# Moving layer 0's row gathers on the scalar queue to column copies by the scalar and vector engines, with new PSUM bank assignments and a split final pair of edge groups

A Trainium2 kernel in raw Bass, reviewed for correctness before it was run.

## The reference

~~~python
import numpy as np
import jax
import jax.numpy as jnp
def _softmax(x, axis=-1):
    return jax.nn.softmax(x, axis=axis)
def _gelu(x):
    return jax.nn.gelu(x, approximate=True)
def _silu(x):
    return jax.nn.silu(x)
def _sigmoid(x):
    return jax.nn.sigmoid(x)
def _layernorm(x, axis=-1, eps=1e-05):
    m = jnp.mean(x, axis=axis, keepdims=True)
    v = jnp.var(x, axis=axis, keepdims=True)
    return (x - m) / jnp.sqrt(v + eps)
def _scatter_add(tgt, idx, src, axis=0):
    return tgt.at[idx].add(src)
def _segment_sum(src, seg, n):
    return jax.ops.segment_sum(src, seg, n)
kernel_name = 'mk_gnn_resnorm_d1_gnn_r8_773186'
def setup_inputs(seed: int=0):
    np.random.seed(seed)
    _w = jnp.asarray
    def _rec_inputs():
        import jax
        import jax.numpy as jnp
        _gk = jax.random.key(seed)
        x = -0.000202 + 1 * jax.random.normal(jax.random.fold_in(_gk, 1), (6250, 128), jnp.float32)
        _s = jax.random.randint(jax.random.fold_in(_gk, 2), (50000,), 0, 6250, jnp.int32)
        _d = jax.random.randint(jax.random.fold_in(_gk, 3), (50000,), 0, 6250, jnp.int32)
        _loop = jnp.arange(6250, dtype=jnp.int32)
        src = jnp.concatenate([_s, _d, _loop])
        dst = jnp.concatenate([_d, _s, _loop])
        _o = jnp.argsort(dst, stable=True)
        src = src[_o]
        dst = dst[_o]
        edge_type_8 = jax.random.randint(jax.random.fold_in(_gk, 12), (106250,), 0, 8, jnp.int32)
        return (x, src, dst, edge_type_8)
    x, src, dst, edge_type_8 = _rec_inputs()
    def _L0_gnn_setup():
        import jax, jax.numpy as jnp
        import numpy as np
        N = 6250
        E = 200000
        D = 128
        R = 8
        L = 3
        def _rgcn_layer(x, src, dst, edge_type, W, W_root, b):
            n = x.shape[0]
            out = x @ W_root + b
            x_src = x[src]
            for r in range(R):
                mask = (edge_type == r).astype(x.dtype)
                agg = jax.ops.segment_sum(x_src * mask[:, None], dst, num_segments=n)
                cnt = jax.ops.segment_sum(mask, dst, num_segments=n)
                mean = agg / jnp.maximum(cnt, 1.0)[:, None]
                out = out + mean @ W[r]
            return out
        key = jax.random.key(seed)
        ks = jax.random.split(key, 6)
        x = jax.random.normal(ks[0], (N, D), dtype=jnp.float32)
        edge_index = jax.random.randint(ks[1], (2, E), 0, N)
        edge_type = jax.random.randint(ks[2], (E,), 0, R)
        scale = 1.0 / np.sqrt(D)
        Ws = jax.random.normal(ks[3], (L, R, D, D), dtype=jnp.float32) * scale
        W_roots = jax.random.normal(ks[4], (L, D, D), dtype=jnp.float32) * scale
        bs = jnp.zeros((L, D), dtype=jnp.float32)
        return {'x': x, 'edge_index': edge_index, 'edge_type': edge_type, 'Ws': Ws, 'W_roots': W_roots, 'bs': bs}
    _L0_gnn_all = _L0_gnn_setup()
    _L0_gnn_in = {k: v for k, v in _L0_gnn_all.items() if k in ('Ws', 'W_roots', 'bs')}
    del _L0_gnn_all
    return {'x': x, 'src': src, 'dst': dst, 'edge_type_8': edge_type_8, 'L0_gnn_Ws': _L0_gnn_in['Ws'], 'L0_gnn_W_roots': _L0_gnn_in['W_roots'], 'L0_gnn_bs': _L0_gnn_in['bs']}
def reference(x, src, dst, edge_type_8, L0_gnn_Ws, L0_gnn_W_roots, L0_gnn_bs):
    import jax
    import jax.numpy as jnp
    def _L0_gnn_ref(x, edge_index, edge_type, Ws, W_roots, bs):
        import jax, jax.numpy as jnp
        import numpy as np
        N = 6250
        E = 200000
        D = 128
        R = 8
        L = 3
        def _rgcn_layer(x, src, dst, edge_type, W, W_root, b):
            n = x.shape[0]
            out = x @ W_root + b
            x_src = x[src]
            for r in range(R):
                mask = (edge_type == r).astype(x.dtype)
                agg = jax.ops.segment_sum(x_src * mask[:, None], dst, num_segments=n)
                cnt = jax.ops.segment_sum(mask, dst, num_segments=n)
                mean = agg / jnp.maximum(cnt, 1.0)[:, None]
                out = out + mean @ W[r]
            return out
        src, dst = (edge_index[0], edge_index[1])
        h = x
        for i in range(L):
            h = _rgcn_layer(h, src, dst, edge_type, Ws[i], W_roots[i], bs[i])
            if i < L - 1:
                h = jax.nn.relu(h)
        return h
    edge_index = jnp.stack([src, dst])
    x = _layernorm(x + _L0_gnn_ref(x, edge_index, edge_type_8, L0_gnn_Ws, L0_gnn_W_roots, L0_gnn_bs), axis=-1)
    return x
_drawn_inputs = setup_inputs
def setup_inputs(seed=0):
    import zlib
    import numpy as np
    out = dict(_drawn_inputs(seed))
    spreads = {'L0_gnn_bs': (0.0, 0.1)}
    factors = {}
    for name, (base, spread) in spreads.items():
        noise = np.random.default_rng([zlib.crc32(name.encode()), seed]).standard_normal(out[name].shape)
        drawn = base * np.exp(spread * noise) if base else spread * noise
        out[name] = jnp.asarray(drawn.astype(out[name].dtype))
    for name, factor in factors.items():
        out[name] = (out[name] * factor).astype(out[name].dtype)
    return out
~~~

## The kernel before

This version passed the check below.

Parts that the change does not touch are left out, as marked.

~~~python
from contextlib import ExitStack
import concourse.bass as bass
from concourse import mybir
F32 = mybir.dt.float32
BF16 = mybir.dt.bfloat16
I32 = mybir.dt.int32
ALU = mybir.AluOpType
ACT = mybir.ActivationFunctionType
AX = mybir.AxisListType
N = 6250
E = 106250
D = 128
R = 8
L = 3
P = 128
EPS = 1e-5
RAW = -(-E // (P * P))
FULL = E // (P * P)
TAIL = (E - FULL * P * P) // P
REST = E - FULL * P * P - TAIL * P
CT = 16
GT = 4
G = 26
LOOKS = [0, 4, 8, 13, 17, 21, 26]
AHEAD = G // 2
PAIR = 2 * GT
NU = -(-E // (P * CT))
UNITS = 4
NU += -NU % UNITS
NT = NU * CT
assert NT % (G * GT) == 0
NQ = NT // GT
FREES = 2
LOADS = 8
SYNC_TILES = (14, 13)
SPACE = 24
COLUMNS = {"act": (GT - 2, (0, 6)), "dve": (GT - 3, (0, 11))}
TURN, LAND, USE = 2, 4, 8
WIN = 16
KEYS = R * WIN
BN = 8
CELLS = BN * R
BUCKETS = -(-N // BN)
NEAR = WIN // BN + 1
BWIN = 32
PARTS = 3
NO_TYPE = 2000
BLK = 512
NB = -(-N // BLK)
NS = -(-N // P)
TB = BLK // P
BANKS = 6
PER = NU // UNITS // NB
NTAIL = N - (NS - 1) * P
NPAD = N + WIN
GROUPS = [-AHEAD + lo - LOOKS[3] for lo in LOOKS[3:-1]]
GROUPS += [q for n in range(NQ // G + 1) for q in (n * G + lo for lo in LOOKS[:-1])]
STARTS = [q + AHEAD for q in GROUPS if q + AHEAD < NQ]
def spread(first, last, n):
    return [first + (last - first) * k // max(n - 1, 1) for k in range(n)]
def column_tiles(who, kind):
    t, (steps,) = COLUMNS[who][0], COLUMNS[who][1][kind:kind + 1]
    found = []
    while steps:
        first = len(found) * steps
        at = [first + k * steps * LOADS // P for k in range(P // LOADS)]
        if at[-1] + USE >= NQ - 1:
            break
        found.append(((at[-1] + USE) * GT + t, at))
    return found
def owners(kind):
    at = spread(16, NQ - 14, SYNC_TILES[1]) if kind else [14, 24] + spread(G + 2, NQ - 10, SYNC_TILES[0] - 2)
    owned = {q * GT + GT - 1: "sync" for q in at}
    if kind == 0:
        owned.update({q * GT + GT - 2: "act_rows" for q in range(G, NQ - 8, SPACE)})
    for who in COLUMNS:
        owned.update({tile: who for tile, _ in column_tiles(who, kind)})
    return owned
OWNERS = [owners(kind) for kind in range(2)]
BPAD = BUCKETS + BWIN
def rgcn(nc, x, src, dst, typ, Ws, Wr, bs, out, table):
    with ExitStack() as ctx:
        def sb(name, shape, dt):
            return ctx.enter_context(nc.sbuf_tensor(name, shape, dt))
        def sem(name):
            return ctx.enter_context(nc.semaphore(name))
        def pair(name):
            return [sem(f"{name}{i}") for i in range(2)]
        ident = sb("ident", [P, P], F32)
        ident_bf = sb("ident_bf", [P, P], BF16)
        zeros = sb("zeros", [P, P], BF16)
# ... lines 92 to 132 left out
        with ExitStack() as first:
            def sb_first(name, shape, dt):
                return first.enter_context(nc.sbuf_tensor(name, shape, dt))
# ... lines 136 to 144 left out
        with ExitStack() as early:
            def sb_early(name, shape, dt):
                return early.enter_context(nc.sbuf_tensor(name, shape, dt))
# ... lines 148 to 171 left out
        ps_a = [ctx.enter_context(nc.psum_tensor(f"ps_a{i}", [P, BLK], F32)) for i in range(2)]
        ps_o = [ctx.enter_context(nc.psum_tensor(f"ps_o{i}", [P, BLK], F32)) for i in range(2)]
        ps_r = [ctx.enter_context(nc.psum_tensor(f"ps_r{i}", [P, BLK], F32)) for i in range(2)]
        ps_c = ps_a + ps_o
        ps_w = [ctx.enter_context(nc.psum_tensor(f"ps_w{i}", [P, BLK], F32)) for i in range(2)]
# ... lines 177 to 203 left out
        cell_full = pair("cell_full")
        cell_free = pair("cell_free")
        turned_full = pair("turned_full")
        turned_free = pair("turned_free")
        windows_full = sem("windows_full")
        weights_full = pair("weights_full")
        weights_free = pair("weights_free")
        weights_step = sem("weights_step")
        h_ready = sem("h_ready")
# ... lines 213 to 215 left out
        sums_ready = [sem(f"sums_ready_{e}") for e in ("pe", "act")]
        rows_full = pair("rows_full")
        table_ready = sem("table_ready")
        src_cols_ready = sem("src_cols_ready")
        ring_free = [sem(f"ring_free{q}") for q in range(FREES)]
        sync_slot_free = sem("sync_slot_free")
        sync_pass_open = sem("sync_pass_open")
        sync_step = sem("sync_step")
        sync_idx_in = pair("sync_idx_in")
        sync_rows_in = pair("sync_rows_in")
        act_idx_in = pair("act_idx_in")
        act_rows_in = pair("act_rows_in")
        act_cols_ready = sem("act_cols_ready")
        act_cols_turned = sem("act_cols_turned")
        act_cols_in = sem("act_cols_in")
        dve_idx_in = pair("dve_idx_in")
        dve_cols_ready = sem("dve_cols_ready")
        dve_cols_turned = sem("dve_cols_turned")
        dve_cols_in = sem("dve_cols_in")
        table_ready_act = sem("table_ready_act")
        gathered = [sem(f"gathered{q}") for q in range(G)]
        block_full = [sem(f"block_full{i}") for i in range(BANKS)]
        block_free = [sem(f"block_free{i}") for i in range(BANKS)]
        oh_full = pair("oh_full")
        oh_free = pair("oh_free")
        a_full = pair("a_full")
        a_free = sem("a_free")
        sums_full = pair("sums_full")
        sums_free = pair("sums_free")
        added = sem("added")
        o_full = pair("o_full")
        o_free = pair("o_free")
        r_full_act = pair("r_full_act")
        r_full_dve = pair("r_full_dve")
        r_free = pair("r_free")
        stats_in = sem("stats_in")
# ... lines 252 to 256 left out
        def take(eng, credit):
            eng.wait_ge(credit, 1)
            eng.sem_inc(credit, -1)
        def load_value(eng, ap, lo, hi, why):
            _, v = nc.values_load_multi_w_load_instructions(
                ap, engines=[eng.engine], min_val=lo, max_val=hi, skip_runtime_bounds_check_because=why)
            return v
        def load_passes(eng):
            return load_value(eng, passes[0:1, 0:1], 1, BUCKETS + 1, "a span of nodes over the window")[0]
        def load_bases(eng, start, n):
            return load_value(eng, base_k[0:1, bass.ds(start, n)], 0, N, "the chip clamps them to N")
        def load_buckets(eng, start, n):
            return load_value(eng, bucket_k[0:1, bass.ds(start, n)], 0, BUCKETS,
                              "the chip clamps them to the number of buckets")
        def block_cols(n):
            return min(BLK, N - n * BLK)
        def tile_rows(n):
            return min(P, N - n * P)
        def blocks_of(n):
            return range(n * TB, min((n + 1) * TB, NS))
        banks = ps_r + ps_a + ps_o
        def turned_cols(who, n):
            return {"act": ps_w, "dve": ps_r}[who][n % 2][:, 0:P]
        block = ctx.enter_context(nc.Block())
        @block.sync
        def _(sp):
            cut = FULL * P * P
            sp.wait_ge(raw_cleared, 3)
            for raw, flat, landed in ((raw_dst, dst, dst_in), (raw_src, src, src_in), (raw_typ, typ, typ_in)):
# ... lines 286 to 292 left out
                if raw is raw_dst:
                    sp.dma_start(raw[TAIL:TAIL + 1, FULL, REST:P],
                                 flat[E - (P - REST):E].rearrange("(p e) -> p e", p=1)).then_inc(landed, 16)
                    for tile in range(TAIL + 1, NT - FULL * P):
                        sp.dma_start(raw[tile:tile + 1, FULL, :],
                                     flat[E - P:E].rearrange("(p e) -> p e", p=1)).then_inc(landed, 16)
            whole = (NS - 1) * P
# ... lines 300 to 313 left out
            for reg in idx_of + rows_of:
                sp.reg_mov(reg, 0)
            def row_numbers(tile, b):
                sp.reg_add(idx_of[b], idx_of[b], 16)
                sp.dma_start(row_idx[0:1, b, :], src[tile * P:(tile + 1) * P].rearrange("(o e) -> o e", o=1))\
                  .then_inc(sync_idx_in[b], 16)
            def gather_rows(source, kind):
                tiles = [i for i in range(NT) if OWNERS[kind].get(i) == "sync"]
                with sp.Fori(0, count_of):
                    take(sp, sync_pass_open)
                    row_numbers(tiles[0], 0)
                    for n, tile in enumerate(tiles):
# ... lines 326 to 330 left out
                        if n >= 2:
                            sp.wait_ge(sync_rows_in[b], rows_before)
                        sp.wait_ge(sync_idx_in[b], idx_now)
                        sp.sem_inc(sync_step, 1)
                        take(sp, sync_step)
                        if tile >= G * GT:
                            take(sp, sync_slot_free)
                        for e in range(0, P, LOADS):
                            node = load_value(sp, row_idx[0:1, b, e:e + LOADS], 0, N - 1,
                                              "the graph's edges join its nodes")
                            for j in range(LOADS):
                                sp.dma_start(ring[e + j:e + j + 1, q, t, :], source[bass.ds(node[j], 1), :])\
                                  .then_inc(sync_rows_in[b], 16)
                    rows_now = [sp.snap(reg) for reg in rows_of]
                    for b in range(2):
                        sp.wait_ge(sync_rows_in[b], rows_now[b])
                    sp.sem_inc(sync_step, 1)
                    take(sp, sync_step)
# ... lines 349 to 352 left out
            with sp.Fori(1, L) as layer:
                for n in range(NB):
# ... lines 355 to 359 left out
                    else:
                        sp.dma_start(table[lo:N, :], rows[0:cols, n * TB, :]).then_inc(table_in, 16)
                sp.wait_ge(table_in, layer * (16 * NB))
                sp.sem_inc(table_ready, 1)
# ... lines 364 to 370 left out
            for n in range(NB):
# ... lines 372 to 377 left out
                else:
                    sp.dma_start(out[lo:N, :], rows[0:cols, n * TB, :]).then_inc(out_in, 16)
            sp.wait_ge(out_in, 16 * NB)
        @block.gpsimd
        def _(pool):
            nc.gpsimd.memset(raw_typ[:, FULL, :], NO_TYPE).then_inc(raw_cleared, 1)
            nc.gpsimd.memset(raw_dst[:, FULL, :], 0).then_inc(raw_cleared, 1)
            nc.gpsimd.memset(raw_src[:, FULL, :], 0).then_inc(raw_cleared, 1)
            nc.gpsimd.memset(ident[:, :], 0.0).then_inc(const_step, 1)
            nc.gpsimd.memset(eps[:, :], EPS).then_inc(const_ready, 1)
            nc.gpsimd.memset(zeros[:, :], 0.0)
# ... lines 389 to 393 left out
            nc.gpsimd.affine_select(out=ident[:, :], in_=ident[:, :], compare_op=ALU.not_equal, fill=1.0,
                                    base=0, pattern=[[-1, P]], channel_multiplier=1).then_inc(const_ready, 1)
            def gather(source, kind):
                for q in range(NQ):
                    take(pool, ring_free[q % FREES])
# ... lines 399 to 417 left out
        def _(dve):
# ... lines 419 to 425 left out
            nc.vector.tensor_copy(ident_bf[:, :], ident[:, :])
            dve.wait_ge(dst_in, 16 * (4 + NT - FULL * P - TAIL - 1))
            nc.vector.tensor_reduce(low_i[:, :], raw_dst[:, :, :], AX.X, ALU.min)
            done(nc.vector.tensor_reduce(high[:, :], raw_dst[:, :, :], AX.X, ALU.max))
# ... lines 430 to 537 left out
            done(nc.vector.tensor_tensor(inv_parts[:, :, 2], inv_rest[:, :], inv_parts[:, :, 1], ALU.subtract))
            def next_windows(look):
                nc.vector.tensor_scalar(base_k[:, :], base_k[:, :], float(WIN), float(N), ALU.add, ALU.min)
                if look:
# ... lines 542 to 545 left out
            def which_bucket(lo, hi):
                tiles = (hi - lo) * GT
                nc.vector.tensor_tensor(
# ... lines 549 to 551 left out
                    .then_inc(weights_step, 1)
            def pick(r, tiles):
                take(dve, weights_full[r])
                take(dve, weights_step)
                nc.vector.tensor_tensor(
# ... lines 557 to 559 left out
                    .then_inc(weights_step, 1)
            def add_parts(r, tiles):
                take(dve, weights_step)
                dve.sem_inc(weights_free[r], 1)
                nc.vector.tensor_reduce(looked[:, 0:tiles],
                                        picked[:, 0:tiles, :, :].rearrange("p c w k -> p c (w k)"),
                                        AX.X, ALU.add).then_inc(weights_step, 1)
            def keep_weights(lo, hi):
# ... lines 568 to 571 left out
            def keys():
                done(nc.vector.tensor_tensor(key[:, :], typ_t[:, 0:NT], rel_k[:, :], ALU.add))
                done(nc.vector.scalar_tensor_tensor(key[:, :], rel_k[:, :], 0.0, key[:, :], ALU.is_ge, ALU.mult))
                done(nc.vector.scalar_tensor_tensor(key[:, :], rel_k[:, :], float(WIN), key[:, :],
                                                    ALU.is_lt, ALU.mult))
            def weigh(q, t):
                b, col = q % 2, q * GT + t
                ins = nc.vector.tensor_scalar(
                    onehot[:, b, t, :], iota_1[:, :], key[:, col:col + 1],
                    weight[:, col:col + 1], ALU.is_equal, ALU.mult)
                if t + 1 == GT:
                    ins.then_inc(oh_full[b], 1)
            def add_out(start, q, t):
                b, at = q // 2 % 2, (q % 2 * GT + t) * WIN
                here = out_t[:, bass.ds(start[t], WIN)]
                take(dve, added)
                nc.vector.tensor_tensor(here, here, ps_o[b][:, at:at + WIN], ALU.add).then_inc(added, 1)
            def copy_columns(n, e):
                b = n % 2
                if e == 0:
                    dve.reg_add(idx_of[b], idx_of[b], 16)
                    dve.wait_ge(dve_idx_in[b], dve.snap(idx_of[b]))
                    dve.sem_inc(dve_step, 1)
                    take(dve, dve_step)
                node = load_value(dve, dve_row_idx[0:1, b, e:e + LOADS], 0, N - 1,
                                  "the graph's edges join its nodes")
                for j in range(LOADS):
                    ins = nc.vector.tensor_copy(dve_cols[:, b, e + j:e + j + 1], h_t[:, bass.ds(node[j], 1)])
                if e + LOADS == P:
                    ins.then_inc(dve_cols_ready, 1)
            def land_columns(n, tile):
                take(dve, dve_cols_turned)
                nc.vector.tensor_copy(ring[:, tile // GT % G, tile % GT, :], turned_cols("dve", n))\
                  .then_inc(dve_cols_in, 1)
            idx_of = [dve.alloc_register(f"dve_idx_done{b}") for b in range(2)]
            for reg in idx_of:
                dve.reg_mov(reg, 0)
            def slot(q, look):
                group = None
                if look:
                    if q + AHEAD < NQ:
                        cells(q + AHEAD)
                    if q in GROUPS and GROUPS.index(q) - 2 < len(STARTS):
                        group = GROUPS.index(q) - 2
                        lo, hi, r = STARTS[group], (STARTS + [NQ])[group + 1], group % 2
                        which_bucket(lo, hi)
                if 2 <= q < NQ + 2:
                    start = load_bases(dve, (q - 2) * GT, GT)
                    if q % 2 == 0:
                        take(dve, o_full[(q - 2) // 2 % 2])
                        dve.sem_inc(sums_free[(q - 2) // 2 % 2], 1)
                if q + 2 < NQ:
                    take(dve, oh_free[q % 2])
                for t in range(GT):
                    if q + 2 < NQ:
                        weigh(q + 2, t)
                    if q >= 2:
                        add_out(start, q - 2, t)
                    if group is not None:
                        if t == 0:
                            pick(r, (hi - lo) * GT)
                        if t == 1:
                            add_parts(r, (hi - lo) * GT)
                        if t == 3:
                            keep_weights(lo, hi)
                if group is not None:
                    take(dve, weights_step)
                if q >= 2 and q % 2 == 1:
                    dve.wait_ge(added, 1)
                    dve.sem_inc(o_free[(q - 2) // 2 % 2], 1)
                for n, (tile, at) in enumerate(column_tiles("dve", 0 if look else 1)):
                    for k in range(P // LOADS):
                        if at[k] == q:
                            copy_columns(n, k * LOADS)
                    if at[-1] + LAND == q:
                        land_columns(n, tile)
            def layer_sums(look):
                with dve.Fori(0, count_of):
                    if look:
                        dve.sem_inc(windows_full, 1)
                    keys()
                    if look:
                        lo, hi = STARTS[0], STARTS[1]
                        for q in range(AHEAD):
                            cells(q)
                            if q == hi + 1:
# ... lines 658 to 663 left out
                    for q in range(2):
                        take(dve, oh_free[q % 2])
                        for t in range(GT):
                            weigh(q, t)
                    for q in range(NQ + 2):
                        slot(q, look)
                    dve.wait_ge(added, 1)
# ... lines 671 to 719 left out
        def _(act):
            def done(ins):
                ins.then_inc(act_step, 1)
                act.wait_ge(act_step, 1)
                act.sem_inc(act_step, -1)
            act.sem_inc(a_free, 1)
# ... lines 726 to 746 left out
            def root_block(n, b):
                cols = block_cols(n)
                take(act, r_full_act[b])
                done(nc.scalar.activation(out_t[:, n * BLK:n * BLK + cols], ps_r[b][:, 0:cols],
                                          ACT.Identity, bias=bias[:, 0:1]))
                act.sem_inc(r_free[b], 1)
            def clear_pad():
                done(nc.scalar.activation(out_t[:, N:NPAD], ident[:, 0:WIN], ACT.Copy, scale=0.0))
            take(act, base_ready)
            nc.scalar.copy(base_k[:, :], base_0[:, :])
            nc.scalar.copy(bucket_k[:, :], bucket_0[:, :])
            nc.scalar.copy(brel_k[:, :], brel_t[:, 0:NT])
            done(nc.scalar.copy(rel_k[:, :], rel_t[:, 0:NT]))
            act.sem_inc(first_ready, 1)
            for n in range(NB):
                b, cols = n % 2, block_cols(n)
                take(act, r_full_act[b])
                done(nc.scalar.copy(h_t[:, n * BLK:n * BLK + cols], ps_r[b][:, 0:cols]))
                act.sem_inc(r_free[b], 1)
            for n in range(NB):
                root_block(n, n % 2)
            clear_pad()
            take(act, passes_ready[1])
            count_of = load_passes(act)
            idx_of = [act.alloc_register(f"act_idx_done{b}") for b in range(2)]
            rows_of = [act.alloc_register(f"act_rows_done{b}") for b in range(2)]
            for reg in idx_of + rows_of:
                act.reg_mov(reg, 0)
            def row_numbers(tile, b):
                act.reg_add(idx_of[b], idx_of[b], 16)
                act.dma_start(act_row_idx[0:1, b, :], src[tile * P:(tile + 1) * P].rearrange("(o e) -> o e", o=1))\
                   .then_inc(act_idx_in[b], 16)
            def gather_rows(source, n, tile, e):
                b, q, t = n % 2, tile // GT % G, tile % GT
                if e == 0:
                    rows_before, idx_now = act.snap(rows_of[b]), act.snap(idx_of[b])
                    act.reg_add(rows_of[b], rows_of[b], P * 16)
                    if n >= 2:
                        act.wait_ge(act_rows_in[b], rows_before)
                    act.wait_ge(act_idx_in[b], idx_now)
                    act.sem_inc(act_step, 1)
                    take(act, act_step)
                node = load_value(act, act_row_idx[0:1, b, e:e + LOADS], 0, N - 1,
                                  "the graph's edges join its nodes")
                for j in range(LOADS):
                    act.dma_start(ring[e + j:e + j + 1, q, t, :], source[bass.ds(node[j], 1), :])\
                       .then_inc(act_rows_in[b], 16)
            def dve_row_numbers(tile, b):
                act.dma_start(dve_row_idx[0:1, b, :], src[tile * P:(tile + 1) * P].rearrange("(o e) -> o e", o=1))\
                   .then_inc(dve_idx_in[b], 16)
            def copy_columns(n, e):
                b = n % 2
                if e == 0:
                    act.wait_ge(act_idx_in[b], act.snap(idx_of[b]))
                    act.sem_inc(act_step, 1)
                    take(act, act_step)
                node = load_value(act, act_row_idx[0:1, b, e:e + LOADS], 0, N - 1,
                                  "the graph's edges join its nodes")
                for j in range(LOADS):
                    ins = nc.scalar.copy(act_cols[:, b, e + j:e + j + 1], h_t[:, bass.ds(node[j], 1)])
                if e + LOADS == P:
                    ins.then_inc(act_cols_ready, 1)
            def land_columns(n, tile):
                take(act, act_cols_turned)
                nc.scalar.copy(ring[:, tile // GT % G, tile % GT, :], turned_cols("act", n)).then_inc(act_cols_in, 1)
            def turned(q, bank):
                b = q % 2
                take(act, r_full_act[b])
                act.sem_inc(cell_free[b], 1)
                take(act, turned_free[b])
                nc.scalar.copy(oh_cell_t[:, b, :], bank[0:CELLS, :]).then_inc(turned_full[b], 1)
            def evacuate(q, kind):
                a, b, at = q % 2, q // 2 % 2, q % 2 * GT
                take(act, a_full[a])
                act.sem_inc(oh_free[a], 1)
                act.sem_inc(ring_free[q % FREES], 1)
                if any(OWNERS[kind].get((q + G) * GT + t) == "sync" for t in range(GT)):
                    act.sem_inc(sync_slot_free, 1)
                if q % 2 == 0:
                    take(act, sums_free[b])
                nc.scalar.copy(sums[:, b, :, at:at + GT, :].rearrange("p r t w -> p t r w"),
                               ps_a[a][:, :].rearrange("p (t r w) -> p t r w", r=R, t=GT))\
                  .then_inc(a_free if q % 2 == 0 else sums_full[b], 1)
            def layer_sums(kind):
                look = kind == 0
                tiles = [i for i in range(NT) if OWNERS[kind].get(i) == "act_rows"]
                mine = column_tiles("act", kind)
                dves = column_tiles("dve", kind)
                with act.Fori(0, count_of):
                    act.sem_inc(root_added, 1)
                    for b, tile in enumerate((tiles + [tile for tile, _ in mine])[0:2]):
                        row_numbers(tile, b)
                    for b, (tile, _) in enumerate(dves[0:2]):
                        dve_row_numbers(tile, b)
                    if look:
                        for q in range(AHEAD):
                            turned(q, banks[q % 4])
                    evacuate(0, kind)
                    for q in range(NQ):
                        if q + 1 < NQ:
                            evacuate(q + 1, kind)
                        if look and 1 <= q and q - 1 + AHEAD < NQ:
                            turned(q - 1 + AHEAD, ps_r[(q - 1 + AHEAD) % 2])
                        for n, tile in enumerate(tiles):
                            for k in range(P // LOADS):
                                if tile // GT - G + 1 + k * 3 // 2 == q:
                                    gather_rows(x, n, tile, k * LOADS)
                                    if k + 1 == P // LOADS and n + 2 < len(tiles):
                                        row_numbers(tiles[n + 2], n % 2)
                        for n, (tile, at) in enumerate(mine):
                            for k in range(P // LOADS):
                                if at[k] == q:
                                    copy_columns(n, k * LOADS)
                            if at[-1] == q and n + 2 < len(mine):
                                row_numbers(mine[n + 2][0], n % 2)
                            if at[-1] + LAND == q:
                                land_columns(n, tile)
                        for n, (tile, at) in enumerate(dves):
                            if at[-1] + LAND == q and n + 2 < len(dves):
                                dve_row_numbers(dves[n + 2][0], n % 2)
                    if tiles:
                        rows_now = [act.snap(reg) for reg in rows_of]
                        for b in range(2):
                            act.wait_ge(act_rows_in[b], rows_now[b])
                    act.sem_inc(sync_pass_open, 1)
                    take(act, sums_ready[1])
            for layer in range(L - 1):
                if layer:
                    take(act, table_ready_act)
                layer_sums(min(layer, 1))
                for n in range(0, NB, 2):
                    take(act, block_full[n % BANKS])
                    part, tiles = tile_rows(n * TB), len(blocks_of(n))
                    done(nc.scalar.activation(
                        rows[0:part, n * TB:n * TB + tiles, :],
                        banks[n % BANKS][0:part, 0:tiles * D].rearrange("p (t d) -> p t d", d=D), ACT.Relu))
                    act.sem_inc(rows_full[0], 1)
                    act.sem_inc(block_free[n % BANKS], 1)
# ... lines 885 to 906 left out
        def _(pe):
# ... lines 908 to 955 left out
            def send_blocks(transpose):
# ... lines 957 to 962 left out
                for i in range(BANKS):
                    take(pe, block_free[i])
            def to_rows(bank, s, at, part):
                return nc.tensor.transpose(bank[0:part, at:at + D], out_t[:, s * P:s * P + part], ident[:, :])
            def root_block(n, b):
# ... lines 968 to 1000 left out
            for n in range(NB):
                root_block(n, n % 2)
            def turn(q, bank):
                b = q % 2
                take(pe, cell_full[b])
# ... lines 1006 to 1009 left out
            def look_up(q):
                b = q % 2
                u = max(i for i, lo in enumerate(STARTS) if lo <= q)
                r = u % 2
                bucket = load_buckets(pe, q * GT, GT)
# ... lines 1015 to 1017 left out
                for t in range(GT):
                    at = ((q - STARTS[u]) * GT + t) * NEAR * PARTS
                    ins = nc.tensor.matmul(ps_w[r][:, at:at + NEAR * PARTS], oh_cell_t[:, b, t * P:(t + 1) * P],
                                           inv_parts[:, bass.ds(bucket[t], NEAR), :].rearrange("p w k -> p (w k)"),
                                           start=True, stop=True)
                ins.then_inc(turned_free[b], 1)
                if q + 1 == (STARTS + [NQ])[u + 1]:
                    nc.tensor.matmul(ps_w[r][:, BLK - 1:BLK], zeros[:, :], zeros[:, 0:1], start=True, stop=True)\
                        .then_inc(weights_full[r], 1)
            done_of = [pe.alloc_register(f"gathers_done{q}") for q in range(G)]
            for reg in done_of:
                pe.reg_mov(reg, 0)
            rows_of = {who: [pe.alloc_register(f"{who}_needed{b}") for b in range(2)]
                       for who in ("sync", "act_rows")}
            for regs in rows_of.values():
                for reg in regs:
                    pe.reg_mov(reg, 0)
            rows_in = {"sync": sync_rows_in, "act_rows": act_rows_in}
            cols_ready = {"act": act_cols_ready, "dve": dve_cols_ready}
            cols_turned = {"act": act_cols_turned, "dve": dve_cols_turned}
            cols_in = {"act": act_cols_in, "dve": dve_cols_in}
            cols = {"act": act_cols, "dve": dve_cols}
            def turn_columns(who, n):
                take(pe, cols_ready[who])
                nc.tensor.transpose(turned_cols(who, n), cols[who][:, n % 2, :], ident[:, :])\
                  .then_inc(cols_turned[who], 1)
            def sum_edges(q, kind):
                b = q % 2
                gathers = sum(q * GT + t not in OWNERS[kind] for t in range(GT))
                pe.reg_add(done_of[q % G], done_of[q % G], gathers * 16)
                take(pe, oh_full[b])
                if b == 0:
                    take(pe, a_free)
                pe.wait_ge(gathered[q % G], pe.snap(done_of[q % G]))
                for t in range(GT):
                    who = OWNERS[kind].get(q * GT + t)
                    if who in rows_of:
                        n = sum(OWNERS[kind].get(i) == who for i in range(q * GT + t))
                        reg = rows_of[who][n % 2]
                        pe.reg_add(reg, reg, P * 16)
                        pe.wait_ge(rows_in[who][n % 2], pe.snap(reg))
                    elif who:
                        take(pe, cols_in[who])
                for t in range(GT):
                    ins = nc.tensor.matmul(ps_a[b][:, t * KEYS:(t + 1) * KEYS], ring[:, q % G, t, :],
                                           onehot[:, b, t, :], start=True, stop=True)
                ins.then_inc(a_full[b], 1)
            def apply_types(u):
                b = u % 2
                take(pe, sums_full[b])
                take(pe, o_free[b])
                for r in range(R):
                    ins = nc.tensor.matmul(ps_o[b][:, 0:PAIR * WIN], w_rel[:, r, :],
                                           sums[:, b, r, :, :].rearrange("p t w -> p (t w)"),
                                           start=(r == 0), stop=(r == R - 1))
                ins.then_inc(o_full[b], 1)
            def layer_sums(kind):
                look = kind == 0
                take_r()
                with pe.Fori(0, count_of):
                    if look:
                        take(pe, windows_full)
                        turn(0, banks[0])
                        turn(1, banks[1])
                        for q in range(AHEAD):
                            if q + 2 < AHEAD:
                                turn(q + 2, banks[(q + 2) % 4])
                            look_up(q)
                    sum_edges(0, kind)
                    for q in range(NQ):
                        if q + 1 < NQ:
                            sum_edges(q + 1, kind)
                        if q % 2 == 1:
                            apply_types(q // 2)
                        for who in COLUMNS:
                            for n, (_, at) in enumerate(column_tiles(who, kind)):
                                if at[-1] + TURN == q:
                                    turn_columns(who, n)
                        if look and 1 <= q and q - 1 + AHEAD < NQ:
                            turn(q - 1 + AHEAD, ps_r[(q - 1 + AHEAD) % 2])
                        if look and 2 <= q and q - 2 + AHEAD < NQ:
                            look_up(q - 2 + AHEAD)
                    if look:
                        pe.sem_inc(windows_free, 1)
                    take(pe, sums_ready[0])
            for layer in range(L - 1):
                layer_sums(min(layer, 1))
                pe.sem_inc(w_used, 1)
                send_blocks(to_rows)
# ... lines 1107 to 1111 left out
            layer_sums(1)
            def with_residual(bank, s, at, part):
                nc.tensor.matmul(bank[0:part, at:at + D], out_t[:, s * P:s * P + part], ident[:, :],
                                 start=True, stop=False)
                return nc.tensor.matmul(bank[0:part, at:at + D], ident[0:part, 0:part], x_again[0:part, s, :],
                                        start=False, stop=True)
            pe.wait_ge(x_in, 64)
            send_blocks(with_residual)
_INS = ["x", "src", "dst", "edge_type_8", "L0_gnn_Ws", "L0_gnn_W_roots", "L0_gnn_bs"]
def kernel(**inputs):
# ... lines 1122 to 1127 left out
    for name in _INS:
        a = _np.ascontiguousarray(inputs[name])
        arrays[f"in_{name}"] = a
        args.append(nc.dram_tensor(f"in_{name}", a.shape, _mybir.dt.from_np(a.dtype), kind="ExternalInput").ap())
    out = nc.dram_tensor("out_rows", (N, D), F32, kind="ExternalOutput").ap()
    table = nc.dram_tensor("node_table", (N, D), F32, kind="Internal").ap()
# ... lines 1134 to 1137 left out
~~~

## The change

Layer 0 stops issuing `act_rows` row DMAs. It takes 24 tiles per pass from `h_t` through ScalarE column copies and 8 through VectorE copies, as the later layers already do. The lookup's transposes in the loop shrink to the single bank `ps_r[0]`, so that `ps_r[1]` can turn ScalarE's columns, and VectorE's columns are turned into unused columns of a `ps_o` bank. The last two edge groups of a pass are applied separately in different `ps_o` banks, so VectorE can start adding the first while the second is still being summed.

~~~diff
--- before.py
+++ after.py
@@ -31,12 +31,12 @@
 assert NT % (G * GT) == 0
 NQ = NT // GT
 FREES = 2
 LOADS = 8
-SYNC_TILES = (14, 13)
-SPACE = 24
-COLUMNS = {"act": (GT - 2, (0, 6)), "dve": (GT - 3, (0, 11))}
+SYNC_TILES = (13, 13)
+COLUMNS = {"act": (GT - 2, (8, 6)), "dve": (GT - 3, (24, 11))}
 TURN, LAND, USE = 2, 4, 8
+TURN_1, LAND_1, USE_1 = 3, 5, 9
 WIN = 16
 KEYS = R * WIN
 BN = 8
 CELLS = BN * R
@@ -63,17 +63,16 @@
     found = []
     while steps:
         first = len(found) * steps
         at = [first + k * steps * LOADS // P for k in range(P // LOADS)]
-        if at[-1] + USE >= NQ - 1:
+        use = at[-1] + (USE_1 if who == "dve" and kind == 0 else USE)
+        if use >= NQ - 1:
             break
-        found.append(((at[-1] + USE) * GT + t, at))
+        found.append((use * GT + t, at))
     return found
 def owners(kind):
-    at = spread(16, NQ - 14, SYNC_TILES[1]) if kind else [14, 24] + spread(G + 2, NQ - 10, SYNC_TILES[0] - 2)
+    at = spread(16, NQ - 14, SYNC_TILES[1]) if kind else [14, 24] + spread(G + 2, NQ - 20, SYNC_TILES[0] - 2)
     owned = {q * GT + GT - 1: "sync" for q in at}
-    if kind == 0:
-        owned.update({q * GT + GT - 2: "act_rows" for q in range(G, NQ - 8, SPACE)})
     for who in COLUMNS:
         owned.update({tile: who for tile, _ in column_tiles(who, kind)})
     return owned
 OWNERS = [owners(kind) for kind in range(2)]
@@ -223,9 +222,8 @@
         sync_step = sem("sync_step")
         sync_idx_in = pair("sync_idx_in")
         sync_rows_in = pair("sync_rows_in")
         act_idx_in = pair("act_idx_in")
-        act_rows_in = pair("act_rows_in")
         act_cols_ready = sem("act_cols_ready")
         act_cols_turned = sem("act_cols_turned")
         act_cols_in = sem("act_cols_in")
         dve_idx_in = pair("dve_idx_in")
@@ -274,10 +272,13 @@
             return min(P, N - n * P)
         def blocks_of(n):
             return range(n * TB, min((n + 1) * TB, NS))
         banks = ps_r + ps_a + ps_o
-        def turned_cols(who, n):
-            return {"act": ps_w, "dve": ps_r}[who][n % 2][:, 0:P]
+        def out_bank(q):
+            return (q // 2 + (q == NQ - 1)) % 2
+        def turned_cols(who, n, kind):
+            bank = {"act": ps_w, "dve": ps_r}[who][n % 2] if kind else ps_r[1]
+            return bank[:, 0:P]
         block = ctx.enter_context(nc.Block())
         @block.sync
         def _(sp):
             cut = FULL * P * P
@@ -581,9 +582,9 @@
                     weight[:, col:col + 1], ALU.is_equal, ALU.mult)
                 if t + 1 == GT:
                     ins.then_inc(oh_full[b], 1)
             def add_out(start, q, t):
-                b, at = q // 2 % 2, (q % 2 * GT + t) * WIN
+                b, at = out_bank(q), (q % 2 * GT + t) * WIN
                 here = out_t[:, bass.ds(start[t], WIN)]
                 take(dve, added)
                 nc.vector.tensor_tensor(here, here, ps_o[b][:, at:at + WIN], ALU.add).then_inc(added, 1)
             def copy_columns(n, e):
@@ -600,9 +601,9 @@
                 if e + LOADS == P:
                     ins.then_inc(dve_cols_ready, 1)
             def land_columns(n, tile):
                 take(dve, dve_cols_turned)
-                nc.vector.tensor_copy(ring[:, tile // GT % G, tile % GT, :], turned_cols("dve", n))\
+                nc.vector.tensor_copy(ring[:, tile // GT % G, tile % GT, :], turned_cols("dve", n, 1))\
                   .then_inc(dve_cols_in, 1)
             idx_of = [dve.alloc_register(f"dve_idx_done{b}") for b in range(2)]
             for reg in idx_of:
                 dve.reg_mov(reg, 0)
@@ -616,18 +617,25 @@
                         lo, hi, r = STARTS[group], (STARTS + [NQ])[group + 1], group % 2
                         which_bucket(lo, hi)
                 if 2 <= q < NQ + 2:
                     start = load_bases(dve, (q - 2) * GT, GT)
-                    if q % 2 == 0:
-                        take(dve, o_full[(q - 2) // 2 % 2])
-                        dve.sem_inc(sums_free[(q - 2) // 2 % 2], 1)
+                    if q % 2 == 0 or q - 2 == NQ - 1:
+                        take(dve, o_full[out_bank(q - 2)])
+                        if q - 2 != NQ - 2:
+                            dve.sem_inc(sums_free[(q - 2) // 2 % 2], 1)
                 if q + 2 < NQ:
                     take(dve, oh_free[q % 2])
                 for t in range(GT):
                     if q + 2 < NQ:
                         weigh(q + 2, t)
                     if q >= 2:
                         add_out(start, q - 2, t)
+                    if look and t == 1:
+                        for n, (tile, at) in enumerate(column_tiles("dve", 0)):
+                            if at[-1] + LAND_1 == q:
+                                nc.vector.tensor_copy(ring[:, tile // GT % G, tile % GT, :],
+                                                      ps_o[out_bank(q - 2)][:, PAIR * WIN:PAIR * WIN + P])\
+                                  .then_inc(dve_cols_in, 1)
                     if group is not None:
                         if t == 0:
                             pick(r, (hi - lo) * GT)
                         if t == 1:
@@ -635,16 +643,16 @@
                         if t == 3:
                             keep_weights(lo, hi)
                 if group is not None:
                     take(dve, weights_step)
-                if q >= 2 and q % 2 == 1:
+                if q >= 2 and (q % 2 == 1 or q - 2 == NQ - 2):
                     dve.wait_ge(added, 1)
-                    dve.sem_inc(o_free[(q - 2) // 2 % 2], 1)
+                    dve.sem_inc(o_free[out_bank(q - 2)], 1)
                 for n, (tile, at) in enumerate(column_tiles("dve", 0 if look else 1)):
                     for k in range(P // LOADS):
                         if at[k] == q:
                             copy_columns(n, k * LOADS)
-                    if at[-1] + LAND == q:
+                    if not look and at[-1] + LAND == q:
                         land_columns(n, tile)
             def layer_sums(look):
                 with dve.Fori(0, count_of):
                     if look:
@@ -768,30 +776,14 @@
             clear_pad()
             take(act, passes_ready[1])
             count_of = load_passes(act)
             idx_of = [act.alloc_register(f"act_idx_done{b}") for b in range(2)]
-            rows_of = [act.alloc_register(f"act_rows_done{b}") for b in range(2)]
-            for reg in idx_of + rows_of:
+            for reg in idx_of:
                 act.reg_mov(reg, 0)
             def row_numbers(tile, b):
                 act.reg_add(idx_of[b], idx_of[b], 16)
                 act.dma_start(act_row_idx[0:1, b, :], src[tile * P:(tile + 1) * P].rearrange("(o e) -> o e", o=1))\
                    .then_inc(act_idx_in[b], 16)
-            def gather_rows(source, n, tile, e):
-                b, q, t = n % 2, tile // GT % G, tile % GT
-                if e == 0:
-                    rows_before, idx_now = act.snap(rows_of[b]), act.snap(idx_of[b])
-                    act.reg_add(rows_of[b], rows_of[b], P * 16)
-                    if n >= 2:
-                        act.wait_ge(act_rows_in[b], rows_before)
-                    act.wait_ge(act_idx_in[b], idx_now)
-                    act.sem_inc(act_step, 1)
-                    take(act, act_step)
-                node = load_value(act, act_row_idx[0:1, b, e:e + LOADS], 0, N - 1,
-                                  "the graph's edges join its nodes")
-                for j in range(LOADS):
-                    act.dma_start(ring[e + j:e + j + 1, q, t, :], source[bass.ds(node[j], 1), :])\
-                       .then_inc(act_rows_in[b], 16)
             def dve_row_numbers(tile, b):
                 act.dma_start(dve_row_idx[0:1, b, :], src[tile * P:(tile + 1) * P].rearrange("(o e) -> o e", o=1))\
                    .then_inc(dve_idx_in[b], 16)
             def copy_columns(n, e):
@@ -805,11 +797,11 @@
                 for j in range(LOADS):
                     ins = nc.scalar.copy(act_cols[:, b, e + j:e + j + 1], h_t[:, bass.ds(node[j], 1)])
                 if e + LOADS == P:
                     ins.then_inc(act_cols_ready, 1)
-            def land_columns(n, tile):
+            def land_columns(n, tile, kind):
                 take(act, act_cols_turned)
-                nc.scalar.copy(ring[:, tile // GT % G, tile % GT, :], turned_cols("act", n)).then_inc(act_cols_in, 1)
+                nc.scalar.copy(ring[:, tile // GT % G, tile % GT, :], turned_cols("act", n, kind)).then_inc(act_cols_in, 1)
             def turned(q, bank):
                 b = q % 2
                 take(act, r_full_act[b])
                 act.sem_inc(cell_free[b], 1)
@@ -828,14 +820,13 @@
                                ps_a[a][:, :].rearrange("p (t r w) -> p t r w", r=R, t=GT))\
                   .then_inc(a_free if q % 2 == 0 else sums_full[b], 1)
             def layer_sums(kind):
                 look = kind == 0
-                tiles = [i for i in range(NT) if OWNERS[kind].get(i) == "act_rows"]
                 mine = column_tiles("act", kind)
                 dves = column_tiles("dve", kind)
                 with act.Fori(0, count_of):
                     act.sem_inc(root_added, 1)
-                    for b, tile in enumerate((tiles + [tile for tile, _ in mine])[0:2]):
+                    for b, tile in enumerate([tile for tile, _ in mine[0:2]]):
                         row_numbers(tile, b)
                     for b, (tile, _) in enumerate(dves[0:2]):
                         dve_row_numbers(tile, b)
                     if look:
@@ -845,30 +836,20 @@
                     for q in range(NQ):
                         if q + 1 < NQ:
                             evacuate(q + 1, kind)
                         if look and 1 <= q and q - 1 + AHEAD < NQ:
-                            turned(q - 1 + AHEAD, ps_r[(q - 1 + AHEAD) % 2])
-                        for n, tile in enumerate(tiles):
-                            for k in range(P // LOADS):
-                                if tile // GT - G + 1 + k * 3 // 2 == q:
-                                    gather_rows(x, n, tile, k * LOADS)
-                                    if k + 1 == P // LOADS and n + 2 < len(tiles):
-                                        row_numbers(tiles[n + 2], n % 2)
+                            turned(q - 1 + AHEAD, ps_r[0])
                         for n, (tile, at) in enumerate(mine):
                             for k in range(P // LOADS):
                                 if at[k] == q:
                                     copy_columns(n, k * LOADS)
                             if at[-1] == q and n + 2 < len(mine):
                                 row_numbers(mine[n + 2][0], n % 2)
                             if at[-1] + LAND == q:
-                                land_columns(n, tile)
+                                land_columns(n, tile, kind)
                         for n, (tile, at) in enumerate(dves):
                             if at[-1] + LAND == q and n + 2 < len(dves):
                                 dve_row_numbers(dves[n + 2][0], n % 2)
-                    if tiles:
-                        rows_now = [act.snap(reg) for reg in rows_of]
-                        for b in range(2):
-                            act.wait_ge(act_rows_in[b], rows_now[b])
                     act.sem_inc(sync_pass_open, 1)
                     take(act, sums_ready[1])
             for layer in range(L - 1):
                 if layer:
@@ -1027,20 +1008,20 @@
             done_of = [pe.alloc_register(f"gathers_done{q}") for q in range(G)]
             for reg in done_of:
                 pe.reg_mov(reg, 0)
             rows_of = {who: [pe.alloc_register(f"{who}_needed{b}") for b in range(2)]
-                       for who in ("sync", "act_rows")}
+                       for who in ("sync",)}
             for regs in rows_of.values():
                 for reg in regs:
                     pe.reg_mov(reg, 0)
-            rows_in = {"sync": sync_rows_in, "act_rows": act_rows_in}
+            rows_in = {"sync": sync_rows_in}
             cols_ready = {"act": act_cols_ready, "dve": dve_cols_ready}
             cols_turned = {"act": act_cols_turned, "dve": dve_cols_turned}
             cols_in = {"act": act_cols_in, "dve": dve_cols_in}
             cols = {"act": act_cols, "dve": dve_cols}
-            def turn_columns(who, n):
+            def turn_columns(who, n, kind):
                 take(pe, cols_ready[who])
-                nc.tensor.transpose(turned_cols(who, n), cols[who][:, n % 2, :], ident[:, :])\
+                nc.tensor.transpose(turned_cols(who, n, kind), cols[who][:, n % 2, :], ident[:, :])\
                   .then_inc(cols_turned[who], 1)
             def sum_edges(q, kind):
                 b = q % 2
                 gathers = sum(q * GT + t not in OWNERS[kind] for t in range(GT))
@@ -1061,17 +1042,37 @@
                 for t in range(GT):
                     ins = nc.tensor.matmul(ps_a[b][:, t * KEYS:(t + 1) * KEYS], ring[:, q % G, t, :],
                                            onehot[:, b, t, :], start=True, stop=True)
                 ins.then_inc(a_full[b], 1)
-            def apply_types(u):
+            def apply_types(u, kind):
                 b = u % 2
                 take(pe, sums_full[b])
                 take(pe, o_free[b])
+                if kind == 0:
+                    for n, (_, at) in enumerate(column_tiles("dve", 0)):
+                        if at[-1] + TURN_1 == 2 * u + 1:
+                            take(pe, cols_ready["dve"])
+                            nc.tensor.transpose(ps_o[b][:, PAIR * WIN:PAIR * WIN + P], dve_cols[:, n % 2, :],
+                                                ident[:, :])
                 for r in range(R):
                     ins = nc.tensor.matmul(ps_o[b][:, 0:PAIR * WIN], w_rel[:, r, :],
                                            sums[:, b, r, :, :].rearrange("p t w -> p (t w)"),
                                            start=(r == 0), stop=(r == R - 1))
                 ins.then_inc(o_full[b], 1)
+            def apply_types_of_last(q):
+                b, half = q // 2 % 2, slice(q % 2 * GT * WIN, (q % 2 + 1) * GT * WIN)
+                if q % 2 == 0:
+                    take(pe, a_free)
+                    pe.sem_inc(a_free, 1)
+                else:
+                    take(pe, sums_full[b])
+                bank = out_bank(q)
+                take(pe, o_free[bank])
+                for r in range(R):
+                    ins = nc.tensor.matmul(ps_o[bank][:, half], w_rel[:, r, :],
+                                           sums[:, b, r, :, :].rearrange("p t w -> p (t w)")[:, half],
+                                           start=(r == 0), stop=(r == R - 1))
+                ins.then_inc(o_full[bank], 1)
             def layer_sums(kind):
                 look = kind == 0
                 take_r()
                 with pe.Fori(0, count_of):
@@ -1084,20 +1085,24 @@
                                 turn(q + 2, banks[(q + 2) % 4])
                             look_up(q)
                     sum_edges(0, kind)
                     for q in range(NQ):
+                        if q == NQ - 2:
+                            apply_types_of_last(q)
                         if q + 1 < NQ:
                             sum_edges(q + 1, kind)
-                        if q % 2 == 1:
-                            apply_types(q // 2)
-                        for who in COLUMNS:
+                        if q == NQ - 1:
+                            apply_types_of_last(q)
+                        elif q % 2 == 1:
+                            apply_types(q // 2, kind)
+                        for who in ("act", "dve") if kind else ("act",):
                             for n, (_, at) in enumerate(column_tiles(who, kind)):
                                 if at[-1] + TURN == q:
-                                    turn_columns(who, n)
-                        if look and 1 <= q and q - 1 + AHEAD < NQ:
-                            turn(q - 1 + AHEAD, ps_r[(q - 1 + AHEAD) % 2])
+                                    turn_columns(who, n, kind)
                         if look and 2 <= q and q - 2 + AHEAD < NQ:
                             look_up(q - 2 + AHEAD)
+                        if look and 1 <= q and q - 1 + AHEAD < NQ:
+                            turn(q - 1 + AHEAD, ps_r[0])
                     if look:
                         pe.sem_inc(windows_free, 1)
                     take(pe, sums_ready[0])
             for layer in range(L - 1):
~~~

## The check

The check is the build for the chip, then a run in the instruction-level simulator with its race detector on. The run must end, and the outputs must be finite and agree with the reference within bounds. The ways it can end:

A. it passes
B. a data race: two accesses to the same memory (SBUF, PSUM or DRAM) that nothing orders, a PSUM bank conflict among them
C. a semaphore race: a wait that different increments can meet, or an increment or clear that is not ordered with a wait and can change what the wait sees
D. deadlock or hang: instructions wait on each other for ever, whether the build finds the cycle, the simulator stops, or the run times out
E. NaN or inf turns up in an output or on the way
F. wrong values: finite, but they differ from the reference by more than the check allows
G. a read of memory that was never written or still holds another tile's data, or an access out of bounds
H. the build refuses the kernel: no space, an operand or instruction that the hardware rules do not allow, or a check of the builder such as low-precision accumulation
I. the chip stops the program with an error

## The review, before the run

Constants: `NQ` = 208, `G` = 26, `AHEAD` = 13. In layer 0, ScalarE owns quads 15+8n (24 tiles, t=2) and VectorE owns 31+24n (8 tiles, t=1). Sync owns 14, 24 and 28+16k (13 tiles, t=3). No tile has two owners, every quad keeps at least two gathers, and `done_of` counts from the same `OWNERS`.

**`ps_r[0]`, now one bank for every lookup transpose.** PE now runs `look_up(q - 2 + AHEAD)` before `turn(q - 1 + AHEAD, ps_r[0])`. The lookup uses `oh_cell_t`, so its wait (in lines not shown) should be on `turned_full`, which ScalarE raises when its copy out of the bank is done. The rewrite therefore follows the read. The prologue ends with `look_up(12)`, so `turn(13)` is safe too.

Swapping the order could stall on `weights_free`. `look_up(S)` at trip S-11 needs VectorE's slot S-13. `sum_edges(S-10)`, earlier in that same trip, already needed slot S-12. There is no cycle.

**`ps_r[1]`, ScalarE's columns.** PE writes it at trip 8n+9 and ScalarE reads it at 8n+11 after `act_cols_turned`. PE takes `act_cols_in` in `sum_edges(8n+15)` at trip 8n+14, before the next write at 8n+17. The two halves of `act_cols` are reused only after that landing.

**`ps_o[b][:, 128:256]`, VectorE's columns.** `at[-1]` = 22+24n, so `TURN_1` gives 25+24n, which is odd and equals 2u+1 with u = 12+12n, bank 0. The landing slot is 27+24n, and `out_bank(25+24n)` is also 0.
- The transpose follows `take(pe, o_free[b])`. The later `o_full` increment covers it, because PE completes in order.
- The first `start=True` matmul clears bits, not data, as the Trainium skill's PSUM page says, and the accumulation touches only columns 0 to 127.
- The copy sits before the t=2 and t=3 additions, so the wait on `added` before `o_free` covers the read.
- Ring slot (31+24n)%26 was last read by quad 5+24n, long done. `sum_edges` takes `dve_cols_in`.
- `cols_ready` and `cols_in` balance at 8 each, and layer 0 does not use `dve_cols_turned` on either side.

**Last pair.** `out_bank(206)` = 1 and `out_bank(207)` = 0.
- `o_full`: VectorE takes at even slots 2 to 208 and at slot 209. PE increments bank 1 for 206 and bank 0 for 207.
- `o_free`: bank 0 has 53 takes and 53 increments; bank 1 has 52 and 52.
- `sums_free[1]` is skipped at slot 208 and given at 209, after both halves are read.
- `a_free`: `sum_edges(206)` leaves it at 0, so only `evacuate(206)` can meet the new take. PE puts the credit back for the next pass, and ScalarE's next increment depends on that pass's `sum_edges(0)`.
- `evacuate(207)` writes `sums` after PE's 206 matmuls, through `sum_edges(207)` and `a_full`.
- Columns 0:64 and 64:128 match `add_out`'s `(q % 2 * GT + t) * WIN`.

**Row numbers.** ScalarE refills `dve_row_idx` at trip 26+24n, after `evacuate(27+24n)`. That depends on VectorE's slot 25, while its last load is in slot 22. `act_row_idx` is refilled after ScalarE's own loads.

**Sync tiles.** Eleven quads are at or above 26, giving eleven `sync_slot_free` credits and eleven takes. The odd count of 13 already works in the later layers, because each pass drains both row semaphores.

**`h_t` in layer 0.** It holds transposed x. ScalarE writes it and waits for the copies in `done` before issuing the row-number DMA that VectorE waits for, so VectorE's reads are ordered. The values are the same fp32 rows.

**Least trust.** `act_cols`, `dve_cols` and `dve_row_idx` are now live during layer 0. Their allocations are not shown, and the `first` and `early` scopes release SBUF for reuse. If these buffers share bytes with lookup-only tensors and nothing orders the accesses, the detector would report it. The use of `act_row_idx` in layer 0 before the change is only weak evidence against that.

Chances: A 75%, B 9%, C 3%, D 4%, E 1%, F 4%, G 2%, H 1%, I 1%.

Forecast: A

## The result

The version passed the check. It also gave the right result on a Trainium2 chip.

## Why

The version passed the check and gave the right result on a Trainium2 chip. No run with a part left out is shown. The reasons below come from reading the code, and each broken variant is not run.

**One bank for the lookup transposes.** PE now issues `look_up(q - 2 + AHEAD)` before `turn(q - 1 + AHEAD, ps_r[0])`. The lookup multiplies by `oh_cell_t`, which ScalarE fills from the bank and signals with `turned_full[b]`. A lookup that waits for that signal cannot finish before ScalarE has read the bank, so the next turn may overwrite it. PE's wait is in lines left out, so this link is inferred. With the old order kept on one bank, PE's last such wait would concern the quad before. The turn could then land while ScalarE still reads, which would be a bank conflict (not run).

**`ps_r[1]` for ScalarE's columns.** Tile n is turned at trip 8n+9 and landed at 8n+11. PE takes `act_cols_in` in `sum_edges(8n+15)`, issued at trip 8n+14. The next turn is at 8n+17. The prologue also uses this bank, for quads 1, 5 and 9, but all thirteen prologue lookups precede trip 9.

**VectorE's columns in `ps_o`.** `PAIR * WIN` is 128, so columns 128 to 255 are outside the accumulation. The last copy falls in slot 24n+22. Adding `TURN_1` gives 24n+25, which is odd and can equal `2 * u + 1`. With `TURN_1` at 2 the sum would be even and the transpose would never be issued. The copy would then read whatever those columns held (not run).

The transpose follows `take(pe, o_free[b])` and precedes the matmul that raises `o_full[b]`. VectorE takes that credit in slot 24n+26, copies in slot 24n+27 between its additions, and returns `o_free` at the end of that slot. With `LAND_1` at 6, the slot would be 24n+28. There `out_bank(q - 2)` is 1, the wrong bank, and bank 0 has already been given back (not run).

The `start=True` matmul that follows does not destroy the transposed data. The Trainium skill's page "PSUM — Partial Sum Buffer" says the flag clears status bits over the bank, not data.

**The last pair.** `out_bank(206)` is 1 and `out_bank(207)` is 0. Pairs 0 to 102 use `ps_o[0]` 52 times and `ps_o[1]` 51 times, so the totals are 53 and 52. VectorE's takes and returns match them.

`if q - 2 != NQ - 2` keeps `sums_free[1]` at 52 increments. Without it a pass would give 53 increments against ScalarE's 52 takes, and the spare credit would weaken the guard on `sums` (not run).

`apply_types_of_last(206)` takes `a_free` to learn that `evacuate(206)` has written its half, then puts the credit back. Suppose it did not (not run). In PE's code, `take(pe, a_free)` in `sum_edges(0)` stands before the matmul that raises `a_full[0]`. In ScalarE's code, `take(act, a_full[a])` in `evacuate(0)` stands before the copy that raises `a_free`. On the next pass or layer, PE would wait for ScalarE and ScalarE for PE.

`evacuate(207)` cannot disturb the early half. It needs `a_full[1]` from `sum_edges(207)`, which PE issues after the matmuls of quad 206, and it writes other columns of `sums`.

**Removed path.** The `act_rows` owner, its semaphore, its PE wait and its end-of-pass wait all go together. `gathers` is counted from the same `OWNERS`. The eleven sync tiles at quads 28 to 188 match eleven `sync_slot_free` credits.

**Not settled.** The allocations of `act_cols`, `dve_cols` and `dve_row_idx` are in lines left out, as are the initial credits other than `a_free`'s. The pass shows no conflict there, but does not show the placement.

## On a chip

The check's race detector covers accesses by two engines to one PSUM bank that nothing orders, for instance VectorE's copy out of `ps_o` against PE's writes. The Trainium skill's page "PSUM — Partial Sum Buffer" says the chip does not arbitrate such accesses but raises an error and may return wrong data. Here the chip run gave the right result, so nothing of that kind showed.

## The review in hindsight

The forecast was right. The deciding step was the credit count for the last pair: "bank 0 has 53 takes and 53 increments; bank 1 has 52 and 52", together with the point that PE puts the `a_free` credit back. These are the places where an uneven split would have stalled or let a buffer be reused early.

The second deciding step was recognising that the swapped order of `look_up` and `turn` is what makes one bank enough, and then checking that the swap brings no new stall.

There is one real gap. For `ps_r[1]` the review counted only the trips inside the loop. It did not mention that the prologue turns quads 1, 5 and 9 through the same bank, as `banks[(q + 2) % 4]` and `turn(1, banks[1])` show. The prologue lookups order those uses, so the conclusion stands, but that case was left unclosed.

Naming the left-out allocations as the least trusted place was fair. The run, not the review, closed it.

## What to carry to other kernels

When two rotating PSUM banks are cut to one, check that the producer's next write comes after a wait that implies the reader is done, and check the prologue's uses of the freed bank as well. When the last trips of a loop take a different bank from the regular rotation, count takes and increments per bank over a whole pass and confirm that the next pass starts with the same credits. When scratch data shares a bank with an accumulation, check that its write comes before the group's first matmul, that its read comes after the group's last matmul and before the bank is returned, and that it lies in columns the group does not touch.
